# A change to a kernel

A Trainium2 kernel in raw Bass. Each change is traced through the code before it is run; then its result is given, and at the end why.

## The kernel

This version passes the check below. Parts that the changes do not touch are left out, as marked.

~~~python
import itertools
from contextlib import ExitStack, contextmanager
import concourse.bass as bass
import numpy as np
from concourse import mybir
F32 = mybir.dt.float32
I32 = mybir.dt.int32
U32 = mybir.dt.uint32
ALU = mybir.AluOpType
ACT = mybir.ActivationFunctionType
AX = mybir.AxisListType
P = 128
T = 1024
# ... lines 14 to 23 left out
EXPERTS = 8
TILES = 2 * T // P + EXPERTS - 1
# ... lines 26 to 32 left out
    def step(self, ins):
        ins.then_inc(self.sem, 1)
        self.n += 1
        self.eng.wait_ge(self.sem, self.base + self.n)
# ... lines 37 to 79 left out
    def take(self, *dims, dt=F32, rows=P):
        n = int(np.prod(dims))
        assert self.at + n <= self.width, (self.at, n, self.width)
        ap = self.buf[0:rows, self.at:self.at + n]
        self.at += n
        if dt != F32:
            ap = ap.bitcast(dt)
        if len(dims) > 1:
            names = "abcde"[:len(dims)]
            ap = ap.rearrange(f"p ({' '.join(names)}) -> p {' '.join(names)}",
                              **{c: d for c, d in zip(names[1:], dims[1:])})
        return ap
def bc(ap, axis, n):
    shape = list(ap.shape)
    return ap.unsqueeze(axis).broadcast_to(shape[:axis] + [n] + shape[axis:])
def shared(nc, ctx, dram):
    k = Core(nc, ctx, dram)
    k.X = k.sb("X", [P, NT, D])
# ... lines 98 to 111 left out
    k.slot_no = k.sb("slot_no", [P, TILES])
# ... lines 113 to 123 left out
    k.big = k.sb("big", [P, 38200])
# ... lines 125 to 142 left out
def constants(k):
    def pool(e):
# ... lines 145 to 156 left out
        e.iota(k.slot_no[:, :], pattern=[[1, TILES]], base=0, channel_multiplier=0,
# ... lines 158 to 187 left out
    def dve(e):
        e.wait_ge(k.const, k.CONST)
        e.wait_ge(k.strip_ok, 3)
        e.tensor_reduce(k.strip8[:, :], k.strips[:, 0].rearrange("p r j -> p j r"), AX.X, ALU.add)
        e.tensor_reduce(k.strip1[:, :], k.strips[:, 1].rearrange("p r j -> p j r"), AX.X, ALU.add)\
# ... lines 193 to 219 left out
def ln_tiles_dve(e, k, ch, at0, free=None, then=None):
# ... lines 221 to 244 left out
def qdq_dve(e, ch, src, dst, s3):
    am, s, rs = s3[:, 0:1], s3[:, 1:2], s3[:, 2:3]
    ch.step(e.tensor_reduce(am, src, AX.X, ALU.max, apply_absolute_value=True))
# ... lines 248 to 256 left out
def attention_qdq(k, l):
# ... lines 258 to 261 left out
    A = Arena(k.arena_buf, 16200)
# ... lines 263 to 280 left out
    S = {n: k.sem("a0_" + n) for n in per_tile + ("wq_ld", "wk_ld", "wp_ld", "w_dq", "w_ps", "w_sb", "hd", "p_sb",
                                                 "pt_ps", "pt_sb")}
# ... lines 283 to 350 left out
    def dve(e):
        ch = k.chain(e, "dve")
# ... lines 353 to 362 left out
        def maxima(t):
# ... lines 364 to 367 left out
            ch.step(e.tensor_reduce(m, s, AX.X, ALU.max))
            e.tensor_tensor(pr[p], s, bc(m, 3, SEQ), ALU.subtract).then_inc(S["d_sb"], 1)
        def outputs(t):
# ... lines 371 to 374 left out
            ch.step(e.tensor_tensor(os[p].rearrange("p (h d) -> p h d", d=HD), o[:, :, 0:HD], bc(ri[p], 2, HD),
# ... lines 376 to 389 left out
        ch.step(e.tensor_reduce(odd, head.rearrange("p (r j) -> p j r", j=2), AX.X, ALU.add))
        e.wait_ge(S["wk_ld"], 48)
        e.tensor_tensor(bkm, bc(odd, 1, KB), bc(bqk[:, 2:4], 2, 2), ALU.mult).then_inc(S["hd"], 1)
# ... lines 393 to 424 left out
    def act(e):
# ... lines 426 to 448 left out
        def exps(t):
            e.wait_ge(S["d_sb"], t + 1)
            for r in (0, 2):
                e.activation(pr[t % 2][:, r:r + 2], pr[t % 2][:, r:r + 2], ACT.Exp, scale=float(HD) ** -0.5)\
# ... lines 453 to 581 left out
        e.wait_ge(k.ctx_ld, 16)
        keys(0)
        weights(0, O)
        e.wait_ge(S["w_sb"], 1)
        turn(0)
        queries(0)
        values(0)
        scores(0)
        turn(1)
        for i in range(NT):
            if i + 1 < NT:
                keys(i + 1)
                queries(i + 1)
                values(i + 1)
            turned(i)
            if i > 0:
                out_rows(i - 1)
            if i + 1 < NT:
                scores(i + 1)
            if i == 0:
                weights(1, O)
                e.wait_ge(S["w_sb"], 2)
            if i > 0:
                result(i - 1)
            outputs(i)
            if i + 2 < NT:
                turn(i + 2)
        front = k.front.get(1)
        if front:
            front["turn"](e, 0)
            front["turn"](e, 1)
            front["logits"](e, 0)
        out_rows(NT - 1)
        if front:
            front["turn"](e, 2)
        result(NT - 1)
        if front:
            front["logits"](e, 1)
    return dict(sp=sp, pool=pool, dve=dve, act=act, pe=pe)
def rank_dve(e, ch, k, mask, s, n, ra, rb):
    groups = s.shape[1]
    a = ra.rearrange("p (g i j) -> p g i j", i=n, j=n)[:, 0:groups]
    b = rb.rearrange("p (g i j) -> p g i j", i=n, j=n)[:, 0:groups]
    ch.mark(e.tensor_tensor(a, bc(s, 2, n), bc(s, 3, n), ALU.is_gt))
    ch.step(e.tensor_tensor(b, bc(s, 2, n), bc(s, 3, n), ALU.is_equal))
    ch.step(e.tensor_tensor(b, b, bc(k.lower[:, 0:n, 0:n], 1, groups), ALU.mult))
    ch.step(e.tensor_tensor(a, a, b, ALU.add))
    ch.step(e.tensor_reduce(mask, a, AX.X, ALU.add))
    ch.step(e.tensor_scalar(mask, mask, 2.0, None, ALU.is_lt))
RANK_STEPS = 6
MOE_SEMS = ("gate_ld", "wts", "xn_st", "lg_ps", "mx", "ex", "mk", "cnt", "hot", "inv_ps", "inv_sb", "inv_t", "inv", "eid",
            "xg0", "xg1", "xg2", "xg3", "xgt_ps", "xgt_sb", "gu_ps", "hs", "h_sb", "ht_ps", "ht_act",
            "y_ps", "y_sb", "y_st0", "y_st1", "ga0", "ga1", "back0", "back1", "back2", "back3", "dv0", "dv1", "sh_ps", "sh_s", "sh_u", "sh_h", "shy_ps", "shy")
def experts(k, l, F, row, base, shared_expert, prefix):
    E = EXPERTS
    NB = -(-F // row)
    WHOLE, PART = F // P, F % P
    RING, YS = 4, 2
    LAG = 1 if shared_expert else 0
    WGU, WD = KB * 2 * F, NB * D
    STRIDE = WD + WGU * shared_expert
    at0, done0 = 8 * l, LOADED + 8 * l
    WB = k.big[:, base:base + E * STRIDE]
    SLOTS = 3
    gu_slot = [k.big[:, base + E * WD + q * WGU:base + E * WD + (q + 1) * WGU] for q in range(SLOTS)]
    U = Arena(k.big[:, 0:3384], 3384)
    idx, inv = U.take(2, NT, dt=I32), U.take(TILES, dt=I32)
    eid = U.take(TILES, dt=I32)
    wA, wB = U.take(NT), U.take(NT)
    low = U.at
    A = Arena(k.big[:, low:3384], 3384 - low)
    hot = A.take(2, NT, P)
    slot = A.take(2, NT, TILES)
    LG, EX, W8, MK, PRE, CN = [A.take(NT, E) for _ in range(6)]
    DM = LG
    mxr, smr, rir, sumd = [A.take(NT) for _ in range(4)]
    pos, pt, pr = [A.take(2, NT) for _ in range(3)]
    GS, GM = A.take(NT, 4), A.take(NT, 4)
    cc, bx = [A.take(E) for _ in range(2)]
    sums = [A.take(2 * E) for _ in range(4)]
    eidf = A.take(TILES)
    run, invT = [hot[:, 1, 3 + n].rearrange("p (t e) -> p t e", e=E) for n in range(4)], hot[:, 1, 7]
    ra, rb = hot[:, 0, 0:4].rearrange("p t m -> p (t m)"), hot[:, 0, 4:8].rearrange("p t m -> p (t m)")
    eq = hot[:, 1, 0:3].rearrange("p t m -> p (t m)")[:, 0:TILES * E].rearrange("p (s e) -> p s e", e=E)
    A = Arena(k.big[:, low:3384], 3384 - low)
    if shared_expert:
        h1, hh = A.take(F), A.take(F)
    else:
        h1 = A.take(WHOLE, P)
    hT = [A.take(NB, P) for _ in (0, 1)]
    xgT = [A.take(KB, P) for _ in (0, 1)]
    ys = [A.take(D) for _ in range(YS)]
    if shared_expert:
        A = Arena(k.big[:, 3384:16200], 16200 - 3384)
        ring = A.take(2 * RING, D)
        FS, FB = 352, (128, 128, 96)
        sg, sh = [A.take(512) for _ in (0, 1)], A.take(2, len(FB), 512)
        XN = A.take(NT, D)
        shg, shu, shd = k.sh_g, k.sh_u, k.sh_d
    else:
        XN = k.XNT.ap().rearrange("p k t -> p (k t)").rearrange("p (u d) -> p u d", d=D)
        ring = XN
    xg, ya = ring[:, 0:RING], ring[:, RING:2 * RING]
    pairs = ring.rearrange("p (n q) d -> p n q d", q=2)
    gw = k.gates[:, shared_expert * 1]
    g = k.dram
    if shared_expert:
        xn_d, yg_d = g["xn"][0:T], g["yg"]
    else:
        xn_d, yg_d = g["xn"], g["yg"][0:2 * T + P]
        to_xn = xn_d[P:].rearrange("(c t p) d -> t p c d", p=P, t=NT)
        from_yg = yg_d[P:].rearrange("(c t p) d -> t p c d", p=P, t=NT)
    if k.moe_at is None:
        S = {n: k.sem("m_" + n) for n in MOE_SEMS}
        k.moe, k.moe_at = S, {n: 0 for n in MOE_SEMS}
    S, start = dict(k.moe), dict(k.moe_at)
    if not shared_expert:
        for q, unused in enumerate(("sh_ps", "sh_u", "shy")):
            S[f"gl{q}"], start[f"gl{q}"] = S[unused], start[unused]
    ends = dict(gate_ld=16 * (1 + 4 * shared_expert), wts=16 * (1 + LAG) * E, xn_st=16 * (NT + 1 - LAG), lg_ps=NT, mx=1, ex=1, mk=1, cnt=1,
                hot=2, inv_ps=1, inv_sb=1, inv_t=1, inv=1, eid=1, xgt_ps=TILES, xgt_sb=TILES, gu_ps=TILES, hs=TILES, h_sb=TILES,
                ht_ps=TILES * LAG, ht_act=TILES * LAG, y_ps=TILES, y_sb=TILES, ga0=16 * NT * LAG, ga1=16 * NT * LAG,
                sh_ps=6, sh_s=6, sh_u=6, sh_h=6, shy_ps=NT, shy=NT)
    ends.update({f"xg{q}": 16 * len(range(q, TILES, RING)) for q in range(RING)})
    for q in range(YS):
        ends[f"y_st{q}"], ends[f"dv{q}"] = [16 * len(range(q, TILES, YS)) * here for here in (LAG, 1 - LAG)]
    ends.update({f"back{n}": 32 * (1 - LAG) for n in range(4)})
    k.moe_at = {n: start[n] + ends[n] for n in MOE_SEMS}
    LOGIT, COUNT, INV = 2 + 2 * LAG, 2 + 2 * LAG, 3 + 2 * LAG
    TURN = (1, 5) if shared_expert else (0, 1)
    if shared_expert:
        GU, HT, Y, XT = (4, 5), (6, 7), (0, 1), (2, 3)
    else:
        GU, Y, XT = (0, 3), (6, 6), (7, 7)
    def gates_up(s):
        b = GU[s % 2]
        return k.bank[:, b:b + 3, :].rearrange("p b (n m) -> p (b n) m", m=P)
    SHB, SHY = (0, 2), (4, 5)
    def after(e, name, n):
        e.wait_ge(S[name], start[name] + n)
    def tell(ins, name, n=1):
        return ins.then_inc(S[name], n)
    def sp(e):
        if shared_expert:
            for dst, src in ((gw, g[prefix + "_gate"]), (shg[:, :, :], g["sh_g"]), (shu[:, :, :], g["sh_u"]),
                             (shd[:, 0:2], g["sh_d"][0:256].rearrange("(b p) d -> p b d", p=P)),
                             (shd[0:96, 2], g["sh_d"][256:352])):
                tell(e.dma_start(dst, src), "gate_ld", 16)
        else:
            tell(e.dma_start(gw, g[prefix + "_gate"]), "gate_ld", 16)
        if not shared_expert:
            e.wait_ge(k.x_tile, LOADED + 8 * min(3, l))
        for x in range(E):
            w = WB[:, x * STRIDE:(x + 1) * STRIDE]
            if shared_expert:
                tell(e.dma_start(w[:, 0:WGU], g[prefix + "_gu"][x].rearrange("p k f -> p (k f)")), "wts", 16)
            tell(e.dma_start(w[0:row, STRIDE - WD:STRIDE].rearrange("p (b d) -> p b d", d=D),
                             g[prefix + "_d"][x].rearrange("(b p) d -> p b d", p=row)), "wts", 16)
        for t in range(NT):
            e.wait_ge(k.ln_out, at0 + t + 1)
            if shared_expert:
                tell(e.dma_start(xn_d[t * P:(t + 1) * P, :], XN[:, t]), "xn_st", 16)
            else:
                tell(e.dma_start(to_xn[t], bc(XN[:, t], 1, 2)), "xn_st", 16)
                if t == 0:
                    tell(e.dma_start(xn_d[0:P], XN[:, 0]), "xn_st", 16)
        if shared_expert:
            return
        after(e, "eid", 1)
        for s in range(TILES):
            x = e.value_load(eid[0:1, s:s + 1], min_val=0, max_val=E - 1)
            if s >= SLOTS:
                after(e, "gu_ps", s - SLOTS + 1)
            tell(e.dma_start(gu_slot[s % SLOTS], g[prefix + "_gu"][bass.ds(x, 1)].rearrange("x p k f -> p (x k f)")),
                 f"gl{s % SLOTS}", 16)
    def sp_last(e):
        for q in range(YS):
            after(e, f"dv{q}", ends[f"dv{q}"])
        for t in range(NT):
            if t >= 4:
                e.wait_ge(k.x_tile, done0 + t - 3)
            tell(e.dma_start(pairs[:, t % 4], from_yg[t]), f"back{t % 4}", 16)
    def pool(e):
        for t in range(0 if ahead else NT):
            ln_rstd_pool(e, k, at0 + t, t % 2)
        if shared_expert:
            for n in range(6):
                after(e, "sh_u", n + 1)
                both = sh[0:FB[n % 3], n // 3, n % 3]
                tell(e.tensor_tensor(both, both, sg[n % 2][0:FB[n % 3]], ALU.mult), "sh_h")
        def fetch(s):
            if s >= RING:
                after(e, "xgt_ps", s - RING + 1)
            tell(e.indirect_dma_start(xg[:, s % RING], None, xn_d, bass.IndirectOffsetOnAxis(ap=inv[:, s:s + 1], axis=0)),
                 f"xg{s % RING}", 16)
        def deliver(s):
            after(e, "y_sb", s + 1)
            if s >= 1:
                after(e, f"dv{(s - 1) % YS}", 16 * ((s - 1) // YS + 1))
            tell(e.indirect_dma_start(yg_d, bass.IndirectOffsetOnAxis(ap=inv[:, s:s + 1], axis=0), ys[s % YS], None),
                 f"dv{s % YS}", 16)
        after(e, "inv", 1)
        after(e, "xn_st", ends["xn_st"])
        for s in range(RING):
            fetch(s)
        for s in range(TILES):
            if s + RING < TILES:
                fetch(s + RING)
            if not shared_expert:
                deliver(s)
        if not shared_expert:
            return
        for q in range(YS):
            after(e, f"y_st{q}", ends[f"y_st{q}"])
        for t in range(NT):
            if t >= 2:
                e.wait_ge(k.x_tile, done0 + t - 1)
            if t == NT - 1 and k.front.get(2):
                k.front[2]["rstd"](e, 0, 4)
            for q in (0, 1):
                tell(e.indirect_dma_start(ya[:, 2 * (t % 2) + q], None, yg_d,
                                          bass.IndirectOffsetOnAxis(ap=idx[:, q, t:t + 1], axis=0)), f"ga{t % 2}", 16)
    def dve(e):
        ch = k.chain(e, "dve")
        if not ahead:
            for t in (0, 1):
                ln_stats_dve(e, k, ch, t, t)
        for n in range(4):
            ch.mark(e.memset(run[n][:, 0:NT], 0.0))
            ch.mark(e.memset(sums[n][:, 0:E], 0.0))
        for t in range(0 if ahead else NT):
            norm_x(e, t)
            if t + 2 < NT:
                ln_stats_dve(e, k, ch, t + 2, t % 2)
        lg = k.bank[:, LOGIT, 0:NT * E].rearrange("p (t e) -> p t e", e=E)
        after(e, "lg_ps", NT)
        ch.step(e.tensor_reduce(mxr, lg, AX.X, ALU.max))
        tell(e.tensor_tensor(LG, lg, bc(mxr, 2, E), ALU.subtract), "mx")
        after(e, "ex", 1)
        ch.step(e.tensor_reduce(smr, EX, AX.X, ALU.add))
        ch.step(e.reciprocal(rir, smr))
        ch.step(e.tensor_tensor(EX, EX, bc(rir, 2, E), ALU.mult))
        if shared_expert:
            ch.step(e.tensor_reduce(GS, EX.rearrange("p t (g e) -> p t g e", g=4), AX.X, ALU.max))
            rank_dve(e, ch, k, GM, GS, 4, ra, rb)
            ch.step(e.tensor_tensor(EX.rearrange("p t (g e) -> p t g e", g=4),
                                    EX.rearrange("p t (g e) -> p t g e", g=4), bc(GM, 3, 2), ALU.mult))
        rank_dve(e, ch, k, MK, EX, E, ra, rb)
        tell(e.tensor_tensor(W8, EX, MK, ALU.mult), "mk")
        after(e, "mk", 1)
        if not shared_expert:
            ch.step(e.tensor_reduce(smr, W8, AX.X, ALU.add))
            ch.step(e.reciprocal(rir, smr))
            ch.step(e.tensor_tensor(W8, W8, bc(rir, 2, E), ALU.mult))
        after(e, "cnt", 1)
        ch.mark(e.tensor_copy(PRE, k.bank[:, COUNT, 0:NT * E].rearrange("p (t e) -> p t e", e=E)))
        ch.step(e.tensor_copy(run[0][:, NT:2 * NT], k.bank[:, COUNT, NT * E:2 * NT * E].rearrange("p (t e) -> p t e", e=E)))
        for n, d in enumerate((1, 2, 4)):
            ch.step(e.tensor_tensor(run[n + 1][:, NT:2 * NT], run[n][:, NT:2 * NT], run[n][:, NT - d:2 * NT - d], ALU.add))
        tot, OFF = run[3][:, 2 * NT - 1], run[3][:, NT - 1:2 * NT - 1]
        ch.step(e.tensor_scalar(cc, tot, 1.0 / P, (P - 1.0) / P - 0.5 + 0.5 / P, ALU.mult, ALU.add))
        ch.step(e.tensor_scalar(sums[0][:, E:2 * E], cc, ROUND, ROUND, ALU.add, ALU.subtract))
        for n, d in enumerate((1, 2, 4)):
            if n == 0:
# ... lines 846 to 851 stand in the diff
        ch.mark(e.tensor_reduce(pos[:, 0], DM, AX.X, ALU.max))
        ch.step(e.tensor_reduce(sumd, DM, AX.X, ALU.add))
        ch.step(e.tensor_tensor(pos[:, 1], sumd, pos[:, 0], ALU.subtract))
        ch.mark(e.tensor_scalar(idx, pos, -1.0, None, ALU.add))
        ch.step(e.tensor_scalar(pt, pos, 1.0 / P, -0.5 - 0.5 / P, ALU.mult, ALU.add))
        ch.step(e.tensor_scalar(pt, pt, ROUND, ROUND, ALU.add, ALU.subtract))
        ch.mark(e.scalar_tensor_tensor(pr, pt, -float(P), pos, ALU.mult, ALU.add))
        ch.step(e.tensor_tensor(slot, bc(pt, 3, TILES), bc(bc(k.slot_no[:, :], 1, NT), 1, 2), ALU.is_equal))
        names = bc(bc(k.token_no[:, :], 2, TILES), 1, 2) if shared_expert else bc(k.token_at[:, :, :], 3, TILES)
        ch.step(e.tensor_tensor(slot, slot, names, ALU.mult))
        for q in (0, 1):
            tell(e.tensor_tensor(hot[:, q], bc(pr[:, q], 2, P), bc(k.row_no[:, :], 1, NT), ALU.is_equal), "hot")
        after(e, "inv_ps", 1)
        tell(e.tensor_copy(invT[0:TILES], k.bank[0:TILES, INV, 0:P]), "inv_sb")
        after(e, "inv_t", 1)
        tell(e.tensor_copy(inv, k.bank[:, INV, P:P + TILES]), "inv")
        for d, w in ((pos[:, 0], wA), (pos[:, 1], wB)):
# ... lines 869 to 877 stand in the diff
                ch.step(e.memset(hT[p][0:PART, WHOLE], 0.0))
        if shared_expert:
            for t in range(NT):
                after(e, "shy_ps", t + 1)
                tell(e.tensor_tensor(k.X[:, t, :], k.X[:, t, :], k.bank[:, SHY[t % 2], 0:D], ALU.add), "shy")
        def product(s):
            after(e, "hs", s + 1)
            if shared_expert:
                if s >= 1:
                    after(e, "ht_ps", s)
                tell(e.tensor_tensor(hh, h1, k.bank[:, GU[s % 2], F:2 * F], ALU.mult), "h_sb")
            else:
                gu, rest = gates_up(s), hT[s % 2][P - PART:P, WHOLE]
                e.tensor_tensor(hT[s % 2][:, 0:WHOLE], h1, gu[:, 12 - WHOLE:12], ALU.mult)
                tell(e.tensor_tensor(rest, rest, gu[P - PART:P, WHOLE], ALU.mult), "h_sb")
        def result(s):
            after(e, "y_ps", s + 1)
            if s >= YS:
                after(e, f"y_st{s % YS}" if LAG else f"dv{s % YS}", 16 * (s // YS))
            tell(e.tensor_copy(ys[s % YS], k.bank[:, Y[s % 2], 0:D]), "y_sb")
        for s in range(TILES):
            product(s)
            if s >= 1 + LAG:
                result(s - 1 - LAG)
        for s in range(TILES - 1 - LAG, TILES):
            result(s)
        def combine(t):
            if shared_expert:
                both = ya[:, 2 * (t % 2):2 * (t % 2) + 2]
                after(e, f"ga{t % 2}", 32 * (t // 2 + 1))
            else:
                both = pairs[:, t % 4]
                after(e, f"back{t % 4}", 16 * (t // 4 + 1))
            ch.step(e.scalar_tensor_tensor(k.X[:, t], both[:, 0], wA[:, t:t + 1], k.X[:, t], ALU.mult, ALU.add))
            e.scalar_tensor_tensor(k.X[:, t], both[:, 1], wB[:, t:t + 1], k.X[:, t], ALU.mult, ALU.add)\
                .then_inc(k.x_tile, 1)
        if not shared_expert and 6 in k.front:
            k.front[6]["combine"] = combine
            return
        for t in range(NT):
            combine(t)
            if shared_expert and k.front.get(2):
                k.front[2]["stats"](e, t)
                for n in {5: (0, 1), 6: (2, 3), 7: (4, 5, 6, 7)}.get(t, ()):
                    k.front[2]["norm"](e, n)
    def rows_in(e, t):
        e.wait_ge(k.xt_ps, at0 + t + 1 + CREDIT)
        dst = k.XNT[:, :, t * P:(t + 1) * P] if shared_expert else k.xT[t % 2][:, :, :]
        if not shared_expert and t >= 2:
            after(e, "lg_ps", t - 1)
        e.copy(dst, k.bank[:, TURN[t % 2], 0:D].rearrange("p (k m) -> p k m", k=KB)).then_inc(k.xt_sb, 1)
    def turn_x(e, t):
        e.wait_ge(k.ln_out, at0 + t + 1)
        e.wait_ge(k.xt_sb, at0 + t + 1)
        for kb in range(KB):
            ins = e.transpose(k.bank[:, TURN[t % 2], kb * P:(kb + 1) * P], XN[:, t, kb * P:(kb + 1) * P], k.ident[:, :])
        ins.then_inc(k.xt_ps, 1)
    def logits(e, t):
        if t == 0:
            after(e, "gate_ld", ends["gate_ld"])
        e.wait_ge(k.xt_sb, at0 + t + 1 + CREDIT)
        xT = k.XNT[:, :, t * P:(t + 1) * P] if shared_expert else k.xT[t % 2]
        tell(mm(e, k.bank[:, LOGIT, t * E:(t + 1) * E], [(xT[:, kb], gw[:, kb]) for kb in range(KB)]), "lg_ps")
    def front_stats(e, t):
        e.wait_ge(k.x_tile, done0 - NT + t + 1)
        ln_stats_dve(e, k, k.chain(e, "dve"), t, t % 2)
    def norm_x(e, t):
        e.wait_ge(k.ln_rstd, at0 + t + 1)
        e.tensor_scalar(XN[:, t], k.X[:, t, :], k.mv[t][:, 0:1], k.rstd[t][:, 0:1], ALU.subtract, ALU.mult)\
            .then_inc(k.ln_out, 1)
    ahead = 3 if shared_expert and l >= 1 else 0
    if ahead:
        k.front[1] = dict(stats=front_stats, norm=norm_x, turn=turn_x, logits=logits, rows=rows_in)
    def pool_first(e):
        if ahead:
            ln_rstd_tiles_pool(e, k, at0, 0, 4)
            ln_rstd_tiles_pool(e, k, at0, 4, 7)
            ln_rstd_tiles_pool(e, k, at0, 7, 8)
    def act(e):
        for t in range(ahead, NT):
            rows_in(e, t)
# ... lines 959 to 993 left out
        after(e, "eid", 1)
        rows(0)
        rows(1)
        for s in range(TILES + LAG):
            if s < TILES:
# ... lines 999 to 1001 left out
            if s + 2 < TILES:
# ... lines 1003 to 1005 left out
        if LAG:
            store(TILES - 1)
    def pe(e):
# ... lines 1009 to 1045 left out
        for q in (0, 1):
            after(e, "hot", q + 1)
            for t in range(NT):
                ins = e.matmul(bank[0:TILES, INV, 0:P], slot[:, q, t], hot[:, q, t], start=q == 0 and t == 0,
# ... lines 1050 to 1052 left out
        tell(e.transpose(bank[:, INV, P:P + TILES], invT[0:TILES], k.ident[0:TILES, 0:TILES]), "inv_t")
# ... lines 1054 to 1065 left out
        def place(s):
            at[s] = e.value_load(eid[0:1, s:s + 1], min_val=0, max_val=(E - 1) * STRIDE if shared_expert else E - 1)
        def gate_up(s):
# ... lines 1069 to 1073 left out
            if shared_expert:
                for c in (0, 1):
# ... lines 1076 to 1078 left out
                    if c == 0 and s + 1 < TILES:
                        place(s + 1)
            else:
                gu = gates_up(s)
                after(e, f"gl{s % SLOTS}", 16 * (s // SLOTS + 1))
                for n in range(2 * F // P):
# ... lines 1085 to 1088 left out
                    if n == 0 and s + 1 < TILES:
# ... lines 1090 to 1098 left out
        def down(s):
# ... lines 1100 to 1102 left out
            for b in range(NB):
                ins = e.matmul(bank[:, Y[s % 2], 0:D], hT[s % 2][0:row, b, :],
                               WB[0:row, bass.ds(at[s] + (WGU + b * D), D) if LAG else bass.ds(at[s] * STRIDE + b * D, D)], start=b == 0, stop=b == NB - 1)
# ... lines 1106 to 1113 left out
        after(e, "eid", 1)
# ... lines 1115 to 1118 left out
        for s in range(TILES + 1 + LAG):
            if s < TILES:
                gate_up(s)
            if LAG and 1 <= s <= TILES:
# ... lines 1123 to 1125 left out
            if s + 2 < TILES:
# ... lines 1127 to 1130 left out
    return stage if shared_expert else dict(stage, sp_last=sp_last)
def attention_wide(k, l):
# ... lines 1133 to 1136 left out
    A = Arena(k.arena_buf, 16200)
# ... lines 1138 to 1149 left out
    A = Arena(k.big[:, 8000:16200], 8200)
    kT = [A.take(T) for _ in range(FIRST)]
    v = A.take(FIRST, NT, HD)
    S = {n: k.sem("a2_" + n) for n in
         ("w0", "w1", "w2", "w3", "o0", "o1", "f_ps", "f_sb", "s_ps", "d_sb", "p_sb", "pb", "qk_ps", "qk_sb", "v_ps", "v_sb", "pt_ps",
          "pt_dve", "wo_ps", "wo_sb", "c_ps", "c_sb")}
# ... lines 1156 to 1222 left out
    def dve(e):
        ch = k.chain(e, "dve")
# ... lines 1225 to 1233 left out
        def softmax(h):
            e.wait_ge(S["s_ps"], h + 1)
            s = k.bank[:, SB_, :].rearrange("p (t m) -> p t m", m=SEQ)
            ch.step(e.tensor_reduce(mx, s, AX.X, ALU.max))
            e.tensor_tensor(s_sb, s, bc(mx, 2, SEQ), ALU.subtract).then_inc(S["d_sb"], 1)
            e.wait_ge(S["p_sb"], h + 1)
            ch.step(e.tensor_reduce(sm, s_sb, AX.X, ALU.add))
# ... lines 1241 to 1243 left out
            e.tensor_tensor(pb, s_sb, bc(ri, 2, SEQ), ALU.mult).then_inc(S["pb"], 1)
# ... lines 1245 to 1282 left out
    def act(e):
        def qk_copy(h):
            for n in range(2 if h < FIRST else 4):
                e.wait_ge(S["qk_ps"], qk_at(h) + n + 1)
                if n < 2:
                    ins = e.mul(qT[h % 2][:, n * HALF:(n + 1) * HALF], k.bank[:, QK0 + n % 2, :], float(HD) ** -0.5)
# ... lines 1289 to 1416 left out
def lora_mixture(k, l):
    E, R = EXPERTS, 16
    at0, done0 = 8 * l, LOADED + 8 * l
    A = Arena(k.big[:, 0:3500], 3500)
# ... lines 1421 to 1426 left out
    LG, EX, MK = [A.take(NT, E) for _ in range(3)]
# ... lines 1428 to 1432 left out
    S = {n: k.sem("l3_" + n) for n in ("ld", "xa_ps", "xa_sb", "shift", "exp", "xw", "at_ps", "at_sb", "y_ps", "x_pre")}
# ... lines 1434 to 1448 left out
    def dve(e):
        ch = k.chain(e, "dve")
# ... lines 1451 to 1458 left out
        ch.step(e.tensor_tensor(LG, XA[:, :, 0:E], bc(gb, 1, NT), ALU.add))
        ch.step(e.tensor_reduce(top, LG, AX.X, ALU.max))
        e.tensor_tensor(EX, LG, bc(top, 2, E), ALU.subtract).then_inc(S["shift"], 1)
# ... lines 1462 to 1464 left out
        ch.step(e.tensor_reduce(sm, EX, AX.X, ALU.add))
        ch.step(e.reciprocal(sm, sm))
        ch.step(e.tensor_tensor(EX, EX, bc(sm, 2, E), ALU.mult))
        for t in range(0, NT, 2):
            xa = XA[:, t:t + 2, E:E + E * R].rearrange("p t (e r) -> p t e r", r=R)
            e.tensor_tensor(xa, xa, bc(EX[:, t:t + 2], 3, R), ALU.mult).then_inc(S["xw"], 1)
# ... lines 1471 to 1552 left out
def retention(k, l):
# ... lines 1554 to 1558 left out
    A, B = Arena(k.big[:, 0:5688], 5688), Arena(k.late[:, 96:2048], 1952)
# ... lines 1560 to 1566 left out
    S = {n: k.sem("r4_" + n) for n in ("q_ps", "q_sb", "wr", "wg", "s_ps", "abd", "o_ps", "var", "root", "yn", "yt_ps",
                                       "yt_sb", "y_ps")}
# ... lines 1569 to 1592 left out
    def dve(e):
        ch = k.chain(e, "dve")
# ... lines 1595 to 1604 left out
        ch.step(e.scalar_tensor_tensor(am, s, float(HD) ** -0.5, dn, ALU.mult, ALU.mult))
# ... lines 1606 to 1723 left out
def feature_attention(k, l):
# ... lines 1725 to 1740 left out
    A, B = Arena(k.big[:, 3384:16200], 16200 - 3384), Arena(k.late, 8800)
# ... lines 1742 to 1752 left out
    S, start = k.again(names)
    for n in ("tm", "less", "sel"):
        S[n], start[n] = k.sem("f6_" + n), 0
# ... lines 1756 to 1761 left out
    def after(e, name, n):
        e.wait_ge(S[name], start[name] + n)
# ... lines 1764 to 1783 left out
    def sp_first(e):
        e.wait_ge(k.moe["y_ps"], k.moe_at["y_ps"] - TILES + NT)
        e.dma_start(cr, k.dram["f6_keys"]).then_inc(S["ld"], 16)
        e.wait_ge(k.moe["y_ps"], k.moe_at["y_ps"] - TILES + 2 * NT)
        e.dma_start(sel, k.dram["f6_tables"]).then_inc(S["sel"], 16)
    def pool(e):
        def keys(t):
            if t >= 2:
                after(e, "s_ps", STEPS * UNITS * (t - 1))
            e.tensor_tensor(cm[t % 2].rearrange("p (v j) d -> p v j d", j=2), bc(cr[:, t], 2, 2),
                            bc(k.strip8[:, :].rearrange("p (v j) -> p v j", j=2), 3, D), ALU.mult).then_inc(S["cm"], 1)
        def queries(t):
# ... lines 1796 to 1798 left out
            e.tensor_tensor(xm[t % 2], bc(k.xs[t % 2][:, :], 1, J), bc(k.strip8[:, :], 2, D), ALU.mult)\
# ... lines 1800 to 1839 left out
    def dve(e):
        ch = k.chain(e, "dve")
# ... lines 1842 to 1847 left out
        def top(u, r):
# ... lines 1849 to 1854 left out
            e.tensor_reduce(nm[t % 2][:, b, c:c + 2 * G:G],
                            k.bank[:, step_bank(step), :].rearrange("p (j n) -> p j n", j=2), AX.X, ALU.max,
# ... lines 1857 to 1912 left out
    def act(e):
# ... lines 1914 to 1927 left out
        def exps(u, pairs):
            for n, pair in pairs:
# ... lines 1930 to 1933 left out
                e.activation(pt[u % 2][:, r].rearrange("p r j n -> p r (j n)"), k.bank[:, b:b + 2, :], ACT.Exp,
                             scale=float(G) ** -0.5).then_inc(S["ex"], 1)
# ... lines 1936 to 2082 left out
def peer_mlp(k, l):
    I = 1024
# ... lines 2085 to 2089 left out
    A, A2 = Arena(k.arena_buf, 16200), Arena(k.late, 8800)
# ... lines 2091 to 2113 left out
    S = {n: k.sem("p7_" + n) for n in names}
# ... lines 2115 to 2181 left out
    def dve(e):
        ch = k.chain(e, "dve")
# ... lines 2184 to 2195 left out
        def both(b):
            r = slice(UB * b, UB * b + UB)
            ch.step(e.tensor_tensor(alls, bc(m0[:, r], 3, TOP), bc(m1[:, r], 2, TOP), ALU.add))
# ... lines 2199 to 2203 left out
            e.tensor_tensor(ex[:, r], m8[:, r], bc(m8[:, r, 0], 2, TOP), ALU.subtract).then_inc(S["top"], 1)
# ... lines 2205 to 2207 left out
        def places(b):
# ... lines 2209 to 2212 left out
            ch.step(e.scalar_tensor_tensor(fb[:, r], fa[:, r], -float(TOP), fk[:, r], ALU.mult, ALU.add))
            for at, f in ((fa, f0), (fb, f1)):
                ch.step(e.tensor_tensor(pick, bc(at[:, r], 3, TOP), bc(bc(eight, 1, TOP), 1, UB), ALU.is_equal))
                ch.step(e.tensor_tensor(pick, pick, bc(f[:, r], 2, TOP), ALU.mult))
                ch.step(e.tensor_reduce(at[:, r], pick, AX.X, ALU.add))
            ch.step(e.scalar_tensor_tensor(ix[:, r], fa[:, r], float(K), fb[:, r], ALU.mult, ALU.add))
# ... lines 2219 to 2221 left out
            ch.step(e.tensor_reduce(sm[:, r], ex[:, r], AX.X, ALU.add))
            ch.step(e.reciprocal(ri[:, r], sm[:, r]))
            e.tensor_tensor(w8[:, r], ex[:, r], bc(ri[:, r], 2, TOP), ALU.mult).then_inc(S["ix"], 1)
        def hot(u):
# ... lines 2226 to 2228 left out
            for c in range(MINE, TOP):
                ch.mark(e.tensor_scalar(OB[u % 2][:, c], iota, ix[:, u, c:c + 1], w8[:, u, c:c + 1], ALU.is_equal, ALU.mult))
# ... lines 2231 to 2258 left out
        hot(0)
# ... lines 2260 to 2262 left out
        hot(1)
# ... lines 2264 to 2267 left out
        hot(2)
# ... lines 2269 to 2272 left out
        hot(3)
# ... lines 2274 to 2277 left out
        hot(4)
# ... lines 2279 to 2281 left out
        hot(5)
        hot_sum(5)
        weighted(4)
        hot(6)
# ... lines 2286 to 2289 left out
        hot(7)
# ... lines 2291 to 2299 left out
    def act(e):
# ... lines 2301 to 2312 left out
        def hot(n, pair):
# ... lines 2314 to 2341 left out
        hot(0, 2)
# ... lines 2343 to 2345 left out
        hot(2, 2)
        silu(7)
        hot(4, 2)
        silu_e(0)
        silu_e(1)
        hot(6, 2)
# ... lines 2352 to 2355 left out
        for n in range(2, IB):
            silu(IB + n)
            hot(2 * n + 4, 2)
        for n in range(EB):
            silu_e(EB + n)
            if n < 2:
                hot(20 + 2 * n, 2)
        for n in range(24, MINE * NT, 2):
            hot(n, 2)
# ... lines 2365 to 2508 left out
def program(nc, dram, out, which=range(LAYERS)):
    with ExitStack() as ctx:
        dram = dict(dram, xn=nc.dram_tensor("xn", (2 * T + P, D), F32, kind="Internal").ap(),
                    yg=nc.dram_tensor("yg", (TILES * P, D), F32, kind="Internal").ap(),
# ... lines 2513 to 2582 left out
~~~

## The check

Each version is built for the chip and then run in the instruction-level simulator with its race detector on. The run must end, and the outputs must be finite and agree with the reference within bounds. A version can fail by a data race, a semaphore race, a deadlock, NaN or inf, wrong values, a read of memory that it has not written, or a refusal by the build. The simulator fills memory that was never written with NaN and refuses most reads of bytes that still belong to an earlier tile. The race detector takes semaphore waits and drains, with what follows from them, as order. Queue order serves between TensorE's matmuls and transposes, except in the row-tile case below; on another engine it does not order a compute instruction's write after an earlier compute instruction's read, whatever the distance. It also counts as data races, when nothing orders them, two engines on one PSUM bank and 32-partition quadrant, reads included; two matmuls from different row tiles of one tiling mode into one bank and quadrant; and two Pool instructions in which different Q7 cores both read or both write the same 16 partitions, the cores being counted from each operand's start partition. A wait on an engine's compute instruction covers its earlier compute instructions. Most reads of SBUF or PSUM bytes last written under another tensor's name are refused, padding included.

## Change 1, to the kernel above

~~~diff
--- before.py
+++ after.py
@@ -846,6 +846,12 @@
                 ch.mark(e.tensor_tensor(PRE, PRE, OFF, ALU.add))
             ch.step(e.tensor_tensor(sums[n + 1][:, E:2 * E], sums[n][:, E:2 * E], sums[n][:, E - d:2 * E - d], ALU.add))
         bend, before_it = sums[3][:, E:2 * E], sums[3][:, E - 1:2 * E - 1]
+        def expert_ids(stride):
+            ch.step(e.tensor_tensor(eq, bc(bend, 1, TILES), bc(k.slot_no[:, :], 2, E), ALU.is_le))
+            ch.step(e.tensor_reduce(eidf, eq, AX.X, ALU.add))
+            tell(e.tensor_scalar(eid, eidf, E - 1.0, stride, ALU.min, ALU.mult), "eid")
+        if not shared_expert:
+            expert_ids(1.0)
         ch.step(e.tensor_scalar(bx, before_it, float(P), 1.0, ALU.mult, ALU.add))
         ch.step(e.tensor_tensor(PRE, PRE, bc(bx, 1, NT), ALU.add))
         ch.step(e.tensor_tensor(DM, PRE, MK, ALU.mult))
@@ -869,9 +875,8 @@
             ch.step(e.tensor_tensor(CN, DM, bc(d, 2, E), ALU.is_equal))
             ch.step(e.tensor_tensor(CN, CN, W8, ALU.mult))
             ch.step(e.tensor_reduce(w, CN, AX.X, ALU.add))
-        ch.step(e.tensor_tensor(eq, bc(bend, 1, TILES), bc(k.slot_no[:, :], 2, E), ALU.is_le))
-        ch.step(e.tensor_reduce(eidf, eq, AX.X, ALU.add))
-        tell(e.tensor_scalar(eid, eidf, E - 1.0, float(STRIDE) if shared_expert else 1.0, ALU.min, ALU.mult), "eid")
+        if shared_expert:
+            expert_ids(float(STRIDE))
         after(e, "eid", 1)
         if not shared_expert:
             for p in (0, 1):
~~~

### Trace

1. The diff in order.
 - Hunk 1 defines `expert_ids`, which writes `eq` (inside `hot[:, 1, 0:3]`), `eidf` and `eid`, and increments `eid`. Without a shared expert it is called right after `bend`, stride 1.0.
 - Hunk 2 removes those three instructions after the `wA`/`wB` loop and keeps them there only for `shared_expert`. `after(e, "eid", 1)` stays.

2. Are the early operands ready? `bend` is `sums[3][:, E:2 * E]`, written by a `ch.step`. TILES = 16 + 7 = 23, so `eq` takes 23*8 = 184 words of the 384 in `hot[:, 1, 0:3]`. `run` starts at row 3 and `ra`, `rb` lie in `hot[:, 0]`, so no live value is overwritten. The reduce of `eq` is stepped before `hot[:, 1]` is written. `eid` has its own columns outside the reused arena, and its value is unchanged.

3. Does SP misuse the early `eid`? It waits for `eid`, loads it, and fills `gu_slot[0..2]`; from s=3 it waits `gu_ps` s-2. The slots lie at `base + E * WD` and above, apart from the expert down weights. Increments still total 1. The semaphore closes, and the shared-expert order is unchanged.

4. What else did a wait on `eid` cover? Before, DVE's increment came after all six `wA`/`wB` steps: `CN = DM == d`, `CN = CN * W8`, `reduce`, twice. Now it comes before `bx`. ACT has `after(e, "eid", 1)`, then `rows(0)`, `rows(1)`. The name `xgt_sb` and the two `xgT` buffers point to `rows` as their writer; its body is left out.

5. Do `xgT` and these inputs share bytes? Relative to `low`: `hot` 0–2048, `slot` +368 to 2416, `LG`/`DM` 2416–2480, `EX` to 2544, `W8` 2544–2608, `MK` to 2672, `PRE` to 2736, `CN` 2736–2800. For the second layout, `bc(odd, 1, KB)` is multiplied by `bc(bqk[:, 2:4], 2, 2)`, hence KB = 2 and D = 256.

6. F is not printed. `gu[P-PART:P, WHOLE]` shares a block between gate and up, which gives PART = 64. With row = 128, the space is 384*WHOLE + 256 + 1024 ≤ 3306, so WHOLE is at most 5. Three PSUM banks of blocks mean 9 or 11 blocks, WHOLE 4 or 5. WHOLE = 5 gives F = 704, which also matches `FS` = 352 as a half. Then `h1` 0–640, `hT` 640–2176, `xgT[0]` 2176–2432, `xgT[1]` 2432–2688, `ys` 2688–3200. `xgT[0]` covers the first 16 columns of `DM`; `xgT[1]` covers the rest of `DM` and all of `W8`. With WHOLE = 4, `xgT` would end at 2304 and miss them, so the overlap rests on the inferred F.

7. Does another edge order them? DVE increments `inv` before the `wA`/`wB` loop. Pool waits `inv`, fetches `xg`, PE transposes, and ACT can write `xgT`. That path covers DVE only through the `inv` copy. The later reads of `DM` and `W8` then have no edge to ACT's writes: DVE's next printed signal for experts is `h_sb`, which itself follows ACT's work. The steps in the loop increment DVE's chain semaphore, and no printed ACT line waits on it. The Trainium skill's overview says engines run in parallel and synchronise only through semaphores; a likely head start for DVE is no order.

8. First trips: DVE releases `inv`, then starts `CN = DM == pos[:, 0]`. Fetch 0 and fetch 1 may proceed, PE increments `xgt_ps` to 1 and 2, and ACT already sees `eid` at its start + 1. `rows(0)` meets `DM`, `rows(1)` meets `DM` and `W8`. The second pass, for `wB`, reads both again. Middle and last tiles, 11 and 22, follow `h_sb` traffic that DVE issues after the loop, so the exposure is at the first trips.

9. Remaining places: the `hT` memsets still follow DVE's stepped loop. `ys` is written by DVE itself, after its own steps on `CN` and `pos`. `hot` and `slot` reads by PE, the transpose of `invT` included, end by `inv_t`, on which DVE waited before `inv`.

10. Forecast: the arithmetic of `eid` holds, but the earlier increment stops protecting `DM` and `W8` from ACT's `xgT` writes. A race report ranks first, ahead of wrong weights, which need unlucky timing. The doubt is the unseen body of `rows` and the inferred F.

Verdict before the run: it fails with a data race (chance of passing: 17 in 100).

### Result

The version failed with a data race.

~~~text
RaceCondition: Single-core race (core 0)
WRITE(big) without proper synchronization with prior op READ(big) which is DVE instruction #774, but this WRITE is only synchronized with DVE instructions through #770.
Prior Instruction I-3078 : DVE TensorTensor wait:S[dve_own]>=403 out=[dt.float32@big_set+2814:[[38200, 128], [1, 64]]] in=[dt.float32@big_set+2494:[[38200, 128], [1, 64]], dt.float32@big_set+2918:[[38200, 128], [1, 8], [0, 8]]] op=AluOpType.is_equal  update:S[dve_own]++1
Current Instruction I-4940 : ACT TensorCopy wait:S[m_xgt_ps]>=24 out=[dt.float32@big_set+2254:[[38200, 128], [1, 256]]] in=[dt.float32@bank_set+3584:[[4096, 128], [1, 256]]]  update:S[m_xgt_sb]++1
~~~

## Trying a fix

Steps 4 to 8 of the trace found this fault. DVE #774 reads `DM` at 2494, the `CN` comparison; ACT writes `xgT[0]` at 2254 to 2510 behind `m_xgt_ps>=24`, ordered only through #770. `low` is 78, so F is 704. ACT needs its own later count; SP and PE can keep the early one.

~~~diff
--- before.py
+++ after.py
@@ -700,5 +700,5 @@
             S[f"gl{q}"], start[f"gl{q}"] = S[unused], start[unused]
     ends = dict(gate_ld=16 * (1 + 4 * shared_expert), wts=16 * (1 + LAG) * E, xn_st=16 * (NT + 1 - LAG), lg_ps=NT, mx=1, ex=1, mk=1, cnt=1,
-                hot=2, inv_ps=1, inv_sb=1, inv_t=1, inv=1, eid=1, xgt_ps=TILES, xgt_sb=TILES, gu_ps=TILES, hs=TILES, h_sb=TILES,
+                hot=2, inv_ps=1, inv_sb=1, inv_t=1, inv=1, eid=2 - LAG, xgt_ps=TILES, xgt_sb=TILES, gu_ps=TILES, hs=TILES, h_sb=TILES,
                 ht_ps=TILES * LAG, ht_act=TILES * LAG, y_ps=TILES, y_sb=TILES, ga0=16 * NT * LAG, ga1=16 * NT * LAG,
                 sh_ps=6, sh_s=6, sh_u=6, sh_h=6, shy_ps=NT, shy=NT)
@@ -882,4 +882,5 @@
             for p in (0, 1):
                 ch.step(e.memset(hT[p][0:PART, WHOLE], 0.0))
+            tell(e.memset(hT[1][0:PART, WHOLE], 0.0), "eid")
         if shared_expert:
             for t in range(NT):
@@ -997,5 +998,5 @@
             after(e, "y_sb", s + 1)
             tell(e.dma_start(yg_d[s * P:(s + 1) * P, :], ys[s % YS]), f"y_st{s % YS}", 16)
-        after(e, "eid", 1)
+        after(e, "eid", ends["eid"])
         rows(0)
         rows(1)
~~~

The second increment follows every stepped read of `DM` and `W8`, and ACT waits for it before `rows(0)`. It is ordered after the first increment, so the waits of SP and PE for one stay sound. `ends` counts two without a shared expert and one with it. DVE needs nothing from `rows` before that point, so no cycle arises. The extra memset repeats a zero and keeps the chain counts. Left-out users of `eid` are the remaining doubt. Chance of passing: 88 in 100.

The patched version passed the check.

The run confirms that the race on `DM` is gone and that no second fault shows; the patched version was not run on a chip. The patch cures the fault: ACT's `rows(0)` and `rows(1)` now follow both `wA`/`wB` passes. SP and PE keep the early count. ACT gives up the early start, and also waits for the `hT` memsets, which it does not need for `DM` or `W8`. The printed code shows no other place to mend.

## Why change 1 failed

The deciding rule is the check's: only semaphore waits and drains, with what follows from them, order two engines. In the passing kernel `eid` was incremented after both `wA`/`wB` passes, so ACT's `after(e, "eid", 1)` covered them. The Trainium skill's architecture overview calls unsynchronised access to one memory a real hazard. A chip could get wrong `wA`/`wB` weights, though the fetch latency gives DVE a head start (not run).

The trace in hindsight. Steps 4 and 7 decided it, and both hold: the lost cover of `eid`, and an `inv` edge that stops at the copy. Recounted: idx 16, `inv` 23, `eid` 23, `wA` and `wB` 16 give `low` = 78. 78 + 2416 = 2494, and 78 + 2176 = 2254, both as in the message.

Step 6 inferred F. The offset settles it, since 2176 = 384*5 + 256 gives WHOLE = 5. Step 4 took the left-out `rows` as the writer of `xgT`. The ACT write from bank offset 3584 = 7*512, the `XT` bank, confirms it. The `xgT[1]` overlap with `W8` follows from the layout and was not reported; the patched version's later ACT wait covers it too.

To carry over. When a semaphore increment moves earlier on its queue, list every access that its waiters relied on it to cover, buffers overlaid in the same arena included. Check that each still has another edge to the first instruction that conflicts with it.
